# Filler matmuls on the TensorEngine queue through the tail between the attention steps and the expert slots

A Trainium2 kernel in raw Bass, reviewed for correctness before it was run.

## The reference

~~~python
import numpy as np
import jax
import jax.numpy as jnp
def _softmax(x, axis=-1):
    return jax.nn.softmax(x, axis=axis)
def _gelu(x):
    return jax.nn.gelu(x, approximate=True)
def _silu(x):
    return jax.nn.silu(x)
def _sigmoid(x):
    return jax.nn.sigmoid(x)
def _layernorm(x, axis=-1, eps=1e-05):
    m = jnp.mean(x, axis=axis, keepdims=True)
    v = jnp.var(x, axis=axis, keepdims=True)
    return (x - m) / jnp.sqrt(v + eps)
def _scatter_add(tgt, idx, src, axis=0):
    return tgt.at[idx].add(src)
def _segment_sum(src, seg, n):
    return jax.ops.segment_sum(src, seg, n)
kernel_name = 'mk_audio_tower_d2_tok_audfeat1024_r4_10583d'
def setup_inputs(seed: int=0):
    np.random.seed(seed)
    _w = jnp.asarray
    def _rec_inputs():
        import jax
        import jax.numpy as jnp
        _rk = jax.random.key(seed)
        x = 7.22013e-05 + 1.00017 * jax.random.normal(jax.random.fold_in(_rk, 1), (64, 64, 256), jnp.float32)
        return x
    x = _rec_inputs()
    def _L0_tok_setup():
        import jax, jax.numpy as jnp
        import numpy as np
        PATCH_LEN = 16
        STRIDE = 8
        D_MODEL = 256
        def _patchify(x):
            B, V, T = x.shape
            pad = jnp.broadcast_to(x[:, :, -1:], (B, V, STRIDE))
            xp = jnp.concatenate([x, pad], axis=-1)
            L = (T + STRIDE - PATCH_LEN) // STRIDE + 1
            idx = jnp.arange(L)[:, None] * STRIDE + jnp.arange(PATCH_LEN)[None, :]
            patches = xp[:, :, idx]
            patches = jnp.transpose(patches, (0, 2, 1, 3))
            return patches.reshape(B, L, V * PATCH_LEN)
        key = jax.random.key(seed)
        k0, k1, k2, k3, k4 = jax.random.split(key, 5)
        B, V, T = (32, 64, 1024)
        c_in = V * PATCH_LEN
        x = jax.random.normal(k0, (B, V, T), dtype=jnp.float32)
        s1 = 1.0 / np.sqrt(c_in)
        s2 = 1.0 / np.sqrt(D_MODEL)
        W1 = jax.random.uniform(k1, (c_in, D_MODEL), jnp.float32, -s1, s1)
        b1 = jax.random.uniform(k2, (D_MODEL,), jnp.float32, -s1, s1)
        W2 = jax.random.uniform(k3, (D_MODEL, D_MODEL), jnp.float32, -s2, s2)
        b2 = jax.random.uniform(k4, (D_MODEL,), jnp.float32, -s2, s2)
        return {'x': x, 'W1': W1, 'b1': b1, 'W2': W2, 'b2': b2}
    _L0_tok_all = _L0_tok_setup()
    _L0_tok_in = {k: v for k, v in _L0_tok_all.items() if k in ('W1', 'b1', 'W2', 'b2')}
    del _L0_tok_all
    def _L0_attn_setup():
        import jax, jax.numpy as jnp
        import numpy as np
        B, S, H, NH = (2, 512, 256, 16)
        HD = H // NH
        SCALE = HD ** (-0.5)
        EPS = 1e-05
        def _weight_quant(w):
            scale = 1.0 / jnp.clip(jnp.mean(jnp.abs(w)), 1e-05)
            wq = jnp.clip(jnp.round(w * scale), -1.0, 1.0) / scale
            return w + jax.lax.stop_gradient(wq - w)
        def _act_quant(x):
            scale = 127.0 / jnp.clip(jnp.max(jnp.abs(x), axis=-1, keepdims=True), 1e-05)
            y = jnp.clip(jnp.round(x * scale), -128.0, 127.0) / scale
            return x + jax.lax.stop_gradient(y - x)
        def _bitlinear(x, w):
            mu = jnp.mean(x, axis=(1, 2), keepdims=True)
            var = jnp.var(x, axis=(1, 2), keepdims=True)
            x_norm = (x - mu) * jax.lax.rsqrt(var + EPS)
            return _act_quant(x_norm) @ _weight_quant(w).T
        key = jax.random.key(seed)
        kx, k1, k2, k3, k4 = jax.random.split(key, 5)
        x = jax.random.normal(kx, (B, S, H), dtype=jnp.float32)
        init = 0.02
        w_q = jax.random.normal(k1, (H, H), dtype=jnp.float32) * init
        w_k = jax.random.normal(k2, (H, H), dtype=jnp.float32) * init
        w_v = jax.random.normal(k3, (H, H), dtype=jnp.float32) * init
        w_o = jax.random.normal(k4, (H, H), dtype=jnp.float32) * init
        return {'x': x, 'w_q': w_q, 'w_k': w_k, 'w_v': w_v, 'w_o': w_o}
    _L0_attn_all = _L0_attn_setup()
    _L0_attn_in = {k: v for k, v in _L0_attn_all.items() if k in ('w_q', 'w_k', 'w_v', 'w_o')}
    del _L0_attn_all
    def _L0_ffn_setup():
        import jax, jax.numpy as jnp
        import numpy as np
        EXPERT_NUM = 8
        CAPACITY = 100
        key = jax.random.key(seed)
        k1, k2, k3 = jax.random.split(key, 3)
        B, S, H, E = (8, 512, 256, EXPERT_NUM)
        x = jax.random.normal(k1, (B, S, H), dtype=jnp.float32)
        w_gate = jax.random.normal(k2, (H, E), dtype=jnp.float32) * 0.02
        w_expert = jax.random.normal(k3, (H, H), dtype=jnp.float32) * 0.02
        b_expert = jnp.zeros((H,), dtype=jnp.float32)
        return {'x': x, 'w_gate': w_gate, 'w_expert': w_expert, 'b_expert': b_expert}
    _L0_ffn_all = _L0_ffn_setup()
    _L0_ffn_in = {k: v for k, v in _L0_ffn_all.items() if k in ('w_gate', 'w_expert', 'b_expert')}
    del _L0_ffn_all
    def _L1_attn_setup():
        import jax, jax.numpy as jnp
        import numpy as np
        B, L, D = (2, 2048, 256)
        key = jax.random.key(seed)
        ks = jax.random.split(key, 6)
        x = jax.random.normal(ks[0], (B, L, D), dtype=jnp.float32)
        mag = jnp.abs(jax.random.normal(ks[1], (D,), dtype=jnp.float32))
        ang = (2.0 * np.pi * jnp.arange(D) / D).astype(jnp.float32)
        phazor_real = mag * jnp.cos(ang)
        phazor_imag = mag * jnp.sin(ang)
        phazor_init_real = jax.random.normal(ks[2], (D,), dtype=jnp.float32)
        phazor_init_imag = jax.random.normal(ks[3], (D,), dtype=jnp.float32)
        last_conv_real = jax.random.normal(ks[4], (D,), dtype=jnp.float32)
        last_conv_imag = jax.random.normal(ks[5], (D,), dtype=jnp.float32)
        return {'x': x, 'phazor_real': phazor_real, 'phazor_imag': phazor_imag, 'phazor_init_real': phazor_init_real, 'phazor_init_imag': phazor_init_imag, 'last_conv_real': last_conv_real, 'last_conv_imag': last_conv_imag}
    _L1_attn_all = _L1_attn_setup()
    _L1_attn_in = {k: v for k, v in _L1_attn_all.items() if k in ('phazor_real', 'phazor_imag', 'phazor_init_real', 'phazor_init_imag', 'last_conv_real', 'last_conv_imag')}
    del _L1_attn_all
    def _L1_ffn_setup():
        import jax, jax.numpy as jnp
        import numpy as np
        E = 8
        TOP_K = 2
        DIM = 256
        HID = 512
        key = jax.random.key(seed)
        k1, k2, k3, k4, k5 = jax.random.split(key, 5)
        s = 0.02
        x = jax.random.normal(k1, (2, 512, DIM), dtype=jnp.float32)
        Wg = jax.random.normal(k2, (DIM, E), dtype=jnp.float32) * s
        W1 = jax.random.normal(k3, (E, DIM, HID), dtype=jnp.float32) * s
        W2 = jax.random.normal(k4, (E, DIM, HID), dtype=jnp.float32) * s
        W3 = jax.random.normal(k5, (E, HID, DIM), dtype=jnp.float32) * s
        return {'x': x, 'Wg': Wg, 'W1': W1, 'W2': W2, 'W3': W3}
    _L1_ffn_all = _L1_ffn_setup()
    _L1_ffn_in = {k: v for k, v in _L1_ffn_all.items() if k in ('Wg', 'W1', 'W2', 'W3')}
    del _L1_ffn_all
    return {'x': x, 'L0_tok_W1': _L0_tok_in['W1'], 'L0_tok_b1': _L0_tok_in['b1'], 'L0_tok_W2': _L0_tok_in['W2'], 'L0_tok_b2': _L0_tok_in['b2'], 'L0_attn_w_q': _L0_attn_in['w_q'], 'L0_attn_w_k': _L0_attn_in['w_k'], 'L0_attn_w_v': _L0_attn_in['w_v'], 'L0_attn_w_o': _L0_attn_in['w_o'], 'L0_ffn_w_gate': _L0_ffn_in['w_gate'], 'L0_ffn_w_expert': _L0_ffn_in['w_expert'], 'L0_ffn_b_expert': _L0_ffn_in['b_expert'], 'L1_attn_phazor_real': _L1_attn_in['phazor_real'], 'L1_attn_phazor_imag': _L1_attn_in['phazor_imag'], 'L1_attn_phazor_init_real': _L1_attn_in['phazor_init_real'], 'L1_attn_phazor_init_imag': _L1_attn_in['phazor_init_imag'], 'L1_attn_last_conv_real': _L1_attn_in['last_conv_real'], 'L1_attn_last_conv_imag': _L1_attn_in['last_conv_imag'], 'L1_ffn_Wg': _L1_ffn_in['Wg'], 'L1_ffn_W1': _L1_ffn_in['W1'], 'L1_ffn_W2': _L1_ffn_in['W2'], 'L1_ffn_W3': _L1_ffn_in['W3']}
def reference(x, L0_tok_W1, L0_tok_b1, L0_tok_W2, L0_tok_b2, L0_attn_w_q, L0_attn_w_k, L0_attn_w_v, L0_attn_w_o, L0_ffn_w_gate, L0_ffn_w_expert, L0_ffn_b_expert, L1_attn_phazor_real, L1_attn_phazor_imag, L1_attn_phazor_init_real, L1_attn_phazor_init_imag, L1_attn_last_conv_real, L1_attn_last_conv_imag, L1_ffn_Wg, L1_ffn_W1, L1_ffn_W2, L1_ffn_W3):
    import jax
    import jax.numpy as jnp
    def _L0_tok_ref(x, W1, b1, W2, b2):
        import jax, jax.numpy as jnp
        import numpy as np
        PATCH_LEN = 16
        STRIDE = 8
        D_MODEL = 256
        def _patchify(x):
            B, V, T = x.shape
            pad = jnp.broadcast_to(x[:, :, -1:], (B, V, STRIDE))
            xp = jnp.concatenate([x, pad], axis=-1)
            L = (T + STRIDE - PATCH_LEN) // STRIDE + 1
            idx = jnp.arange(L)[:, None] * STRIDE + jnp.arange(PATCH_LEN)[None, :]
            patches = xp[:, :, idx]
            patches = jnp.transpose(patches, (0, 2, 1, 3))
            return patches.reshape(B, L, V * PATCH_LEN)
        p = _patchify(x)
        h = jax.nn.relu(jnp.einsum('blc,cd->bld', p, W1) + b1)
        out = jnp.einsum('bld,de->ble', h, W2) + b2
        return out
    def _L0_attn_ref(x, w_q, w_k, w_v, w_o):
        import jax, jax.numpy as jnp
        import numpy as np
        B, S, H, NH = (2, 512, 256, 16)
        HD = H // NH
        SCALE = HD ** (-0.5)
        EPS = 1e-05
        def _weight_quant(w):
            scale = 1.0 / jnp.clip(jnp.mean(jnp.abs(w)), 1e-05)
            wq = jnp.clip(jnp.round(w * scale), -1.0, 1.0) / scale
            return w + jax.lax.stop_gradient(wq - w)
        def _act_quant(x):
            scale = 127.0 / jnp.clip(jnp.max(jnp.abs(x), axis=-1, keepdims=True), 1e-05)
            y = jnp.clip(jnp.round(x * scale), -128.0, 127.0) / scale
            return x + jax.lax.stop_gradient(y - x)
        def _bitlinear(x, w):
            mu = jnp.mean(x, axis=(1, 2), keepdims=True)
            var = jnp.var(x, axis=(1, 2), keepdims=True)
            x_norm = (x - mu) * jax.lax.rsqrt(var + EPS)
            return _act_quant(x_norm) @ _weight_quant(w).T
        bsz, seq_len, hidden = x.shape
        q = _bitlinear(x, w_q).reshape(bsz, seq_len, NH, HD).transpose(0, 2, 1, 3)
        k = _bitlinear(x, w_k).reshape(bsz, seq_len, NH, HD).transpose(0, 2, 1, 3)
        v = _bitlinear(x, w_v).reshape(bsz, seq_len, NH, HD).transpose(0, 2, 1, 3)
        scores = jnp.einsum('bhqd,bhkd->bhqk', q, k) * SCALE
        attn = jax.nn.softmax(scores, axis=-1)
        out = jnp.einsum('bhqk,bhkd->bhqd', attn, v)
        out = out.transpose(0, 2, 1, 3).reshape(bsz, seq_len, hidden)
        return _bitlinear(out, w_o)
    def _L0_ffn_ref(x, w_gate, w_expert, b_expert):
        import jax, jax.numpy as jnp
        import numpy as np
        EXPERT_NUM = 8
        CAPACITY = 100
        B, S, H = x.shape
        E, C = (EXPERT_NUM, CAPACITY)
        hs = x.reshape(-1, H)
        logits = hs @ w_gate
        probs = jax.nn.softmax(logits, axis=1)
        best = jnp.argmax(probs, axis=1)
        mask = jax.nn.one_hot(best, E, dtype=jnp.int32)
        gate = jnp.sum(probs * mask.astype(probs.dtype), axis=1)
        locations = jnp.cumsum(mask, axis=0) - 1
        mask = mask * (locations < C).astype(jnp.int32)
        loc_sum = jnp.sum(locations * mask, axis=1)
        new_gates = gate[:, None] * mask.astype(probs.dtype)
        loc_oh = jax.nn.one_hot(loc_sum, C, dtype=probs.dtype)
        combine = new_gates[:, :, None] * loc_oh[:, None, :]
        dispatch = (combine != 0).astype(hs.dtype)
        dispatched = jnp.einsum('tec,th->ech', dispatch, hs).reshape(E * C, H)
        expert_out = dispatched @ w_expert + b_expert
        combined = combine.reshape(-1, E * C) @ expert_out
        return combined.reshape(B, S, H)
    def _L1_attn_ref(x, phazor_real, phazor_imag, phazor_init_real, phazor_init_imag, last_conv_real, last_conv_imag):
        import jax, jax.numpy as jnp
        import numpy as np
        B, L, D = (2, 2048, 256)
        b, length, dim = x.shape
        dtype = x.dtype
        ph = jnp.exp(-(phazor_real * phazor_real + phazor_imag * phazor_imag)) * jnp.exp(1j * jnp.arctan2(phazor_imag, phazor_real))
        prog = jnp.power(ph[None, :], jnp.arange(length)[:, None])
        pinit = phazor_init_real + 1j * phazor_init_imag
        filt = prog * pinit[None, :]
        filt_fft = jnp.fft.fft(filt, n=2 * length, axis=0)
        x_fft = jnp.fft.fft(x.astype(jnp.complex64), n=2 * length, axis=1)
        conv = jnp.fft.ifft(filt_fft[None, :, :] * x_fft, axis=1)[:, :length, :]
        last = (last_conv_real + 1j * last_conv_imag)[None, None, :]
        conv_with_past = conv + last * prog[None, :, :] * ph[None, None, :]
        return conv_with_past.real.astype(dtype)
    def _L1_ffn_ref(x, Wg, W1, W2, W3):
        import jax, jax.numpy as jnp
        import numpy as np
        E = 8
        TOP_K = 2
        DIM = 256
        HID = 512
        B, T, C = x.shape
        xf = x.reshape(-1, C)
        logits = xf @ Wg
        top_w, top_i = jax.lax.top_k(logits, TOP_K)
        top_w = jax.nn.softmax(top_w, axis=-1)
        one_hot = jax.nn.one_hot(top_i, E, dtype=xf.dtype)
        combine = jnp.einsum('nk,nke->ne', top_w, one_hot)
        h = jnp.einsum('nc,ech->enh', xf, W1)
        g = jnp.einsum('nc,ech->enh', xf, W2)
        y = jnp.einsum('enh,ehc->enc', jax.nn.silu(h) * g, W3)
        out = jnp.einsum('enc,ne->nc', y, combine)
        return out.reshape(B, T, C)
    h = _L0_tok_ref(x, L0_tok_W1, L0_tok_b1, L0_tok_W2, L0_tok_b2)
    h = h + _L0_attn_ref(_layernorm(h, axis=-1), L0_attn_w_q, L0_attn_w_k, L0_attn_w_v, L0_attn_w_o)
    h = h + _L0_ffn_ref(_layernorm(h, axis=-1), L0_ffn_w_gate, L0_ffn_w_expert, L0_ffn_b_expert)
    h = h + _L1_attn_ref(_layernorm(h, axis=-1), L1_attn_phazor_real, L1_attn_phazor_imag, L1_attn_phazor_init_real, L1_attn_phazor_init_imag, L1_attn_last_conv_real, L1_attn_last_conv_imag)
    h = h + _L1_ffn_ref(_layernorm(h, axis=-1), L1_ffn_Wg, L1_ffn_W1, L1_ffn_W2, L1_ffn_W3)
    return h
_drawn_inputs = setup_inputs
def setup_inputs(seed=0):
    import zlib
    import numpy as np
    out = dict(_drawn_inputs(seed))
    spreads = {'L0_ffn_b_expert': (0.0, 0.411)}
    factors = {'L0_attn_w_q': 4.425,
     'L0_attn_w_k': 4.028,
     'L1_ffn_Wg': 7.398,
     'L1_ffn_W1': 6.893,
     'L1_ffn_W2': 6.738,
     'L1_ffn_W3': 6.773}
    for name, (base, spread) in spreads.items():
        noise = np.random.default_rng([zlib.crc32(name.encode()), seed]).standard_normal(out[name].shape)
        drawn = base * np.exp(spread * noise) if base else spread * noise
        out[name] = jnp.asarray(drawn.astype(out[name].dtype))
    for name, factor in factors.items():
        out[name] = (out[name] * factor).astype(out[name].dtype)
    return out
~~~

## The kernel before

This version passed the check below.

Parts that the change does not touch are left out, as marked.

~~~python
from contextlib import ExitStack
import concourse.bass as bass
from concourse import mybir
F32 = mybir.dt.float32
BF16 = mybir.dt.bfloat16
I32 = mybir.dt.int32
ALU = mybir.AluOpType
ACT = mybir.ActivationFunctionType
AX = mybir.AxisListType.X
def audio_tower_kernel(
    nc, x, W1, b1, W2, b2, w_q, w_k, w_v, w_o, w_gate, w_expert, b_expert,
    ph_re, ph_im, pi_re, pi_im, lc_re, lc_im, Wg, M1, M2, M3, out,
):
    P = 128
    B, V, T_IN = x.shape
    DM = W1.shape[1]
    CH = DM // P
    STRIDE = 8
    L = T_IN // STRIDE
    NTOK = B * L
    TILES = NTOK // P
    TS = 4
    STEPS = TILES // TS
    SB = B // STEPS
    SN = TS * P
    BT = P // L
    NH = 16
    HD = DM // NH
    DBLK = DM // 32
    VW = HD + 1
    E = w_gate.shape[1]
    DE = DM + E
    CAPACITY = 100
    HID = M1.shape[2]
    HC = HID // P
    EPS = 1e-5
    MAGIC = 12582912.0
    SLOTS = (2 * NTOK + E * (P - 1)) // P
    EARLY = 2 * TS
    FIRST = TILES - TS
    FULL_EARLY, FULL = ((2 * n * P - E * (P - 1) + P - 1) // P for n in (EARLY, FIRST))
    MORE = FULL - FULL_EARLY
    REST = SLOTS - FULL
    WHOLE = REST - E
    MIXED = FULL + E
    FAR = float(P * 1024)
    assert L == 32 and BT == TS and HD == 16 and STEPS == 4 and SLOTS % 2 == 1 and FULL % 2 == 1
    xs = nc.dram_tensor("mixture_rows_in", [NTOK, DM], F32, kind="Internal").ap()
    acc = nc.dram_tensor("mixture_rows_out", [NTOK + P, DM], F32, kind="Internal").ap()
# ... lines 50 to 52 left out
    with ExitStack() as ctx:
        def sb(name, shape, dt=F32):
            return ctx.enter_context(nc.sbuf_tensor(name, shape, dt))
        def sem(name):
            return ctx.enter_context(nc.semaphore(name))
        def part(t, lo, n):
# ... lines 59 to 62 left out
            return a[:, lo:lo + n]
        ident_b = sb("ident_b", [P, P], BF16)
        ident = sb("ident", [P, P])
        ones = sb("ones", [P, P])
# ... lines 67 to 80 left out
        WT = sb("WT", [P, CH, 4, DM], BF16)
        WE = sb("WE", [P, CH, DE])
        bias3 = sb("bias3", [P, 2, DM], BF16)
        Wgs = sb("Wgs", [P, CH, E])
        M1s = sb("M1s", [P, E, CH, HID])
# ... lines 86 to 90 left out
        H = sb("H", [P, TILES, DM])
        EO = sb("EO", [P, TS, DE])
# ... lines 93 to 102 left out
        QT = sb("QT", [P, TS, DBLK, 32])
        KT = sb("KT", [P, TS, DBLK, 64])
        Eb = sb("Eb", [P, 2, NH, 32])
        PT = sb("PT", [P, 2, NH, 32])
        O = [sb(f"O{u}", [P, TS, DM]) for u in range(2)]
        N3 = sb("N3", [P, TS, DM])
        xT3 = sb("xT3", [P, CH * SN])[:]
        RT = sb("RT", [P, CH * SN])[:]
        X4 = [part(m, 0, TS * DM).rearrange("p (t d) -> p t d", t=TS) for m in (Eb, PT, x1, vtok)]
        VX_W = BT * TS * NH * VW
# ... lines 113 to 117 left out
        RH = 3
# ... lines 119 to 160 left out
        SR = SB1
# ... lines 162 to 166 left out
        CT = sb("CT", [P, CH, L + 1])
        ST = sb("ST", [P, CH, L + 1])
# ... lines 169 to 190 left out
        psum = ctx.enter_context(nc.psum_tensor("psum", [P, 8, 512], F32))
# ... lines 192 to 206 left out
        g_decay = sem("g_decay")
        v_tile, v_dst, v_ssm_added = (sem(n) for n in "v_tile v_dst v_ssm_added".split())
        v_chain, v_ask, v_batch_in, v_xq_rows, v_batch_att, v_oq_rows = (
            sem(n) for n in "v_chain v_ask v_batch_in v_xq_rows v_batch_att v_oq_rows".split())
        v_att_added, v_norm2, v_scales, v_qk, v_less_max, v_probsT = (
            sem(n) for n in "v_att_added v_norm2 v_scales v_qk v_less_max v_probsT".split())
        v_att_rows, v_abs_sum, v_ternary, v_ssm_out, v_mask = (
            sem(n) for n in "v_att_rows v_abs_sum v_ternary v_ssm_out v_mask".split())
# ... lines 215 to 253 left out
        LAGS = range(6)
        A_LAG, B_LAG, C_LAG, D_LAG, N_LAG, S_LAG = LAGS
        SLOTS_OF_STEPS = STEPS + C_LAG
        @block.sync
        def _(sp):
# ... lines 259 to 302 left out
            for i in range(STEPS):
                sp.wait_ge(a_norm4, TS * (i + 1))
                sp.dma_start(xs_tiles[:, TS * i:TS * (i + 1), :], X4[i]).then_inc(d_xs[i], 16)
                sp.wait_ge(v_ssm_added, i + 1)
                sp.dma_start(acc_tiles[:, TS * i:TS * (i + 1), :], H[:, TS * i:TS * (i + 1), :]).then_inc(d_acc[i], 16)
            sp.wait_ge(d_deliver, 16 * MIXED)
# ... lines 309 to 313 left out
        def _(pool):
            gp = nc.gpsimd
            gp.iota(row_no[:], pattern=[[1, P]], base=0, channel_multiplier=0,
                    allow_small_or_imprecise_dtypes=True).then_inc(g_const, 1)
            for t, v in ((ident_b, 0.0), (ident, 0.0), (tri_b, 1.0), (batch_mean, 1.0 / L), (ones_e, 1.0),
                         (ones, 1.0), (ones_b, 1.0), (mhalf, -0.5), (mask2, 0.0), (zeros, 0.0)):
                gp.memset(t if t is zeros else t[:], v).then_inc(g_const, 1)
            gp.iota(rank_w[:], pattern=[[-1, E]], base=E, channel_multiplier=0,
                    allow_small_or_imprecise_dtypes=True).then_inc(g_const, 1)
            gp.iota(slot_no[:], pattern=[[1, SLOTS]], base=0, channel_multiplier=0,
                    allow_small_or_imprecise_dtypes=True).then_inc(g_const, 1)
            pool.wait_ge(g_const, 13)
            for t in (ident_b, ident):
                gp.affine_select(out=t[:], in_=t[:], compare_op=ALU.not_equal, fill=1.0, base=0,
                                 pattern=[[-1, P]], channel_multiplier=1).then_inc(g_const, 1)
# ... lines 329 to 338 left out
            gp.iota(row_p[:], pattern=[[0, 1]], base=0, channel_multiplier=1,
                    allow_small_or_imprecise_dtypes=True).then_inc(g_const, 1)
            gp.iota(tile_no[:], pattern=[[0, 2], [P, TILES]], base=P, channel_multiplier=0,
                    allow_small_or_imprecise_dtypes=True).then_inc(g_const, 1)
            gp.iota(unread[:], pattern=[[-NTOK, 2]], base=NTOK + P, channel_multiplier=1,
                    allow_small_or_imprecise_dtypes=True).then_inc(g_const, 1)
            gp.iota(expert_no[:], pattern=[[1, E]], base=0, channel_multiplier=0,
                    allow_small_or_imprecise_dtypes=True).then_inc(g_const, 1)
            asked = [0]
            def power(dst, src):
# ... lines 349 to 466 left out
        def _(act):
# ... lines 468 to 481 left out
            for n, v in enumerate((ph_re, ph_im, pi_re, pi_im, lc_re, lc_im)):
                act.dma_start(vec[:, n, :], v.rearrange("(c p) -> p c", p=P),
                              allow_slow_non_contiguous=True).then_inc(d_vec, 16)
            act.dma_start(b1c[:], b1.rearrange("(c p) -> p c", p=P), allow_slow_non_contiguous=True).then_inc(d_b, 16)
            act.dma_start(biases[:, 0, :], b2.partition_broadcast(P)).then_inc(d_b, 16)
            act.dma_start(biases[:, 1, :], b_expert.partition_broadcast(P)).then_inc(d_b, 16)
# ... lines 488 to 748 left out
        def _(dve):
# ... lines 750 to 776 left out
            dve.wait_ge(d_att, 64)
            v.tensor_reduce(wsum[:], wraw, AX, ALU.add, apply_absolute_value=True).then_inc(v_abs_sum, 1)
            dve.wait_ge(d_b, 48)
            hi, mid = bias_part[:, 0], bias_part[:, 1]
# ... lines 781 to 784 left out
            ln(v.tensor_copy(mid, bias_rest))
            ln(v.tensor_scalar(bias3[:], hi, ident[:, 0:1], None, ALU.mult))
            own()
            ln(v.tensor_tensor(bias_rest, bias_rest, mid, ALU.subtract))
            ln(v.scalar_tensor_tensor(bias3[:], mid, ident[:, 1:2], bias3[:], ALU.mult, ALU.add))
            own()
            v.scalar_tensor_tensor(bias3[:], bias_rest, ident[:, 2:3], bias3[:], ALU.mult, ALU.add).then_inc(v_biases, 1)
            dve.wait_ge(d_vec, 96)
            pr, pim = vec[:, 0, :], vec[:, 1, :]
# ... lines 794 to 893 left out
            def scales(S, rows, weights, signal, later=0):
                ln(v.tensor_reduce(S["am"][:], rows, AX, ALU.max, apply_absolute_value=True))
                answered(later)
                own()
# ... lines 898 to 1018 left out
            def ssm_added(i, S, rows):
# ... lines 1020 to 1022 left out
                for n_, r_ in enumerate(rows):
                    h_ = hh[:, w * n_:w * (n_ + 1)]
                    r = v.tensor_tensor(h_, h_, r_, ALU.add)
                r.then_inc(v_ssm_added, 1)
                dve.wait_ge(v_ssm_added, i + 1)
                norm_stats(S, lambda t_: H[:, TS * i + t_, :])
                ask_rstd(S)
# ... lines 1030 to 1065 left out
            def att_added(i):
                added = []
                for t_ in range(TS):
# ... lines 1069 to 1072 left out
                    if t_ < TS - 1:
                        added.append(ln(r))
                r.then_inc(v_att_added, 1)
                norm_stats(SD, lambda t_: H[:, TS * i + t_, :], added + [(v_att_added, i + 1)])
                ask_rstd(SD)
            def att_norm2(i):
# ... lines 1079 to 1098 left out
            def att_rows(i):
                dve.wait_ge(p_values, BT * (i + 1))
                wait(dve, p_norm2T, i - 1)
                HB = NH // 4
# ... lines 1103 to 1561 left out
        def _(pe):
            mm = nc.tensor.matmul
            tr = nc.tensor.transpose
            def layer1(i, c, lo=0, hi=STRIDE):
# ... lines 1566 to 1571 left out
                for n, r in list(enumerate(order))[lo:hi]:
# ... lines 1573 to 1577 left out
                    elif r == 0 and c == 0:
                        pe.wait_ge(a_sorted, i)
                    last = mm(bank[6 + c], W1s[:, r, P * c:P * (c + 1)],
                              xr[:, i % 2, r].rearrange("p b l -> p (b l)"),
                              start=(n == 0), stop=(n == STRIDE - 1))
                if hi == STRIDE:
                    last.then_inc(p_layer1, 1)
            def layer2(i):
# ... lines 1586 to 1589 left out
                for t in range(TS):
                    z = bank[6 + t // 2][:, DM * (t % 2):DM * (t % 2 + 1)]
                    for c in range(CH):
                        mm(z, h1T[:, c, P * t:P * (t + 1)], W2s[:, c, :], start=(c == 0), stop=False)
                    mm(z, ones_b[:], bias3[:, 0, :], start=False, stop=True).then_inc(p_layer2, 1)
            def scores(i, slot, batches):
                pe.wait_ge(a_k_masked, i + 1)
                wait(pe, a_norm2T, done(slot - 1, D_LAG))
                wait(pe, a_norm3T, done(slot - 1, N_LAG))
                for b in batches:
                    wait(pe, v_less_max, BT * i + b - 1)
                    for n in range(DBLK):
                        for t in range(TS):
                            last = mm(bank[b % 2][32 * t:32 * t + 32, 64 * n:64 * n + 64],
                                      QT[32 * b:32 * b + 32, t, n, :], KT[32 * b:32 * b + 32, t, n, :],
                                      start=True, stop=True)
                    last.then_inc(p_scores, 1)
            def values(i, slot, batches):
# ... lines 1608 to 1615 left out
                for h in range(NH):
                    w = TS * VW
                    for b in batches:
                        last = mm(bank[2 + h // 4][32 * b:32 * b + 32, w * (h % 4):w * (h % 4 + 1)],
                                  PT[:, b % 2, h, :], Vx[:, b, :, h, :], start=True, stop=True)
                last.then_inc(p_values, len(batches))
            def state_rows(i, z):
# ... lines 1623 to 1640 left out
            def logits(i, z):
                pe.wait_ge(a_norm4T, i + 1)
                for t in range(TS):
                    for c in range(CH):
                        last = mm(z[:, E * t:E * (t + 1)], x4T[i][:, c, P * t:P * (t + 1)],
                                  Wgs[:, c, :], start=(c == 0), stop=(c == CH - 1))
                last.then_inc(p_logits, 1)
            def places0(i, to):
# ... lines 1649 to 1651 left out
                here = TS * i
                mm(z, tri_b[:], mk[:, here:here + TS, :], start=True, stop=False)
                for n in range(here):
                    mm(z, ones_b[:], mk[:, n:n + 1, :].to_broadcast([P, TS, E]), start=False, stop=False)
                for t in range(TS - 1):
                    last = mm(z[:, t + 1:TS, :], ones_b[:], mk[:, here + t:here + t + 1, :].to_broadcast([P, TS - 1 - t, E]),
                              start=False, stop=(t == TS - 2))
                last.then_inc(p_places, 1)
            def att_mean(i):
                pe.wait_ge(v_batch_att, i + 1)
                mm(bank[3][:, 0:2 * TS], batch_mean[:], SD["bs"][:].rearrange("p a t -> p (a t)"),
                   start=True, stop=True).then_inc(p_batch_att, 1)
            def att_columns(i):
                pe.wait_ge(v_oq_rows, i + 1)
                for c in range(CH):
                    for t in range(TS):
                        last = tr(bank[3].bitcast(BF16)[:, SN * c + P * t:SN * c + P * (t + 1)],
                                  oq[:, t, P * c:P * (c + 1)], ident_b[:])
                last.then_inc(p_oqT, 1)
            def att_proj(i):
                pe.wait_ge(a_oqT, i + 1)
                for t in range(TS):
                    for c in range(CH):
                        last = mm(bank[6 + t // 2][:, DM * (t % 2):DM * (t % 2 + 1)], oqT[:, c, P * t:P * (t + 1)],
                                  WT[:, c, 3, :], start=(c == 0), stop=(c == CH - 1))
                    last.then_inc(p_proj, 1)
            def norm2_columns(i):
                pe.wait_ge(v_norm2, i + 1)
                for t in range(TS):
                    if i >= NORM2_ACT:
                        pe.wait_ge(a_norm2, TS * (i - NORM2_ACT) + t + 1)
                    for c in range(CH):
                        last = tr(bank[c][:, P * t:P * (t + 1)], O[i % 2][:, t, P * c:P * (c + 1)], ident[:])
                last.then_inc(p_norm2T, 1)
            def expert_rows(i, tiles=range(TS)):
                pe.wait_ge(a_norm2T, i + 1)
                pe.wait_ge(v_att_added, i + 1)
                for t in tiles:
                    wait(pe, a_expert, TS * i + t - 1)
                    z = bank[6 + t % 2]
                    mm(z[:, 0:DE], xT[:, 0, P * t:P * (t + 1)], WE[:, 0, :], start=True, stop=False)
                    mm(z[:, 0:DM], ones_b[:], bias3[:, 1, :], start=False, stop=False)
                    mm(z[:, 0:DE], xT[:, 1, P * t:P * (t + 1)], WE[:, 1, :], start=False, stop=True
                       ).then_inc(p_expert, 1)
            def batch_mean_in(i, slot):
                pe.wait_ge(v_batch_in, i + 1)
                wait(pe, v_att_rows, done(slot - 1, C_LAG))
                mm(bank[2][:, 0:TS], batch_mean[:], SB1["bs"][:, 0, :], start=True, stop=True).then_inc(p_batch_in, 1)
            def in_columns(i):
                if i == 0:
                    pe.wait_ge(a_ternaryT, CH)
                pe.wait_ge(v_xq_rows, i + 1)
                for c in range(CH):
                    for t in range(TS):
                        last = tr(bank[4].bitcast(BF16)[:, SN * c + P * t:SN * c + P * (t + 1)],
                                  xq[:, t, P * c:P * (c + 1)], ident_b[:])
                last.then_inc(p_xqT, 1)
            def qkv(i, slot):
                pe.wait_ge(a_xqT, i + 1)
                if slot < STEPS:
                    wait(pe, v_att_rows, done(slot, C_LAG))
                else:
                    wait(pe, a_oqT, done(slot, D_LAG))
                pe.wait_ge(v_xq_rows, i + 1)
                for t in range(TS):
                    wait(pe, a_qkv, TS * i + t - 1)
                    for c in range(CH):
                        mm(bank[(3, 5)[t % 2]], xqT[:, c, P * t:P * (t + 1)],
                           WT[:, c, 0:2, :].rearrange("p w d -> p (w d)"), start=(c == 0), stop=(c == CH - 1))
                    for c in range(CH):
                        last = mm(bank[(2, 4)[t % 2]][:, 0:DM], xqT[:, c, P * t:P * (t + 1)],
                                  WT[:, c, 2, :], start=(c == 0), stop=(c == CH - 1))
                    last.then_inc(p_qkv, 1)
            layer1(0, 0)
            pe.wait_ge(g_const, 19)
            pe.wait_ge(v_abs_sum, 1)
            mm(bank[2][:, 0:4], ones[:], wsum[:], start=True, stop=True).then_inc(p_abs_sum, 1)
            layer1(0, 1)
            layer2(0)
            pe.wait_ge(v_ternary, 1)
            for c in range(CH):
                for w in range(4):
                    for o in range(CH):
                        last = tr(bank[4 + c].bitcast(BF16)[:, DM * w + P * o:DM * w + P * (o + 1)],
                                  wter[:, w, o, P * c:P * (c + 1)], ident_b[:])
                last.then_inc(p_ternaryT, 1)
            layer1(1, 0, 0, 4)
            batch_mean_in(0, 1)
            layer1(1, 0, 4)
            layer1(1, 1, 0, 3)
            in_columns(0)
            layer1(1, 1, 3)
            qkv(0, 1)
            layer2(1)
            layer1(2, 0, 0, 3)
            scores(0, 2, range(0, 2))
            layer1(2, 0, 3, 6)
            batch_mean_in(1, 2)
            layer1(2, 0, 6)
            scores(0, 2, range(2, BT))
            layer1(2, 1, 0, 2)
            in_columns(1)
            layer1(2, 1, 2)
            values(0, 2, range(0, 2))
            layer2(2)
            values(0, 2, range(2, BT))
            qkv(1, 2)
            layer1(3, 0, 0, 5)
            pe.wait_ge(v_att_rows, 1)
            pe.wait_ge(a_qkv, TS * 2)
            att_mean(0)
            layer1(3, 0, 5)
            scores(1, 3, range(0, 2))
            layer1(3, 1, 0, 2)
            batch_mean_in(2, 3)
            layer1(3, 1, 2, 5)
            scores(1, 3, range(2, BT))
            layer1(3, 1, 5, 7)
            att_columns(0)
            layer1(3, 1, 7)
            in_columns(2)
            pe.wait_ge(a_hidden, CH * STEPS)
            att_proj(0)
            values(1, 3, range(0, 2))
            pe.wait_ge(v_att_added, 1)
            layer2(3)
            values(1, 3, range(2, BT))
            qkv(2, 3)
            wait(pe, v_less_max, BT * done(3, C_LAG))
            norm2_columns(0)
            pe.wait_ge(a_qkv, TS * 3)
            att_mean(1)
            pe.wait_ge(d_we, 48)
            pe.wait_ge(a_embed, STEPS)
            expert_rows(0)
            for slot in range(STEPS, SLOTS_OF_STEPS):
                iA, iB, iC, iD, iN, iS = (step_of(slot, lag) for lag in LAGS)
                if iN is not None and not (iN <= 1):
                    places0(iN, bank[6])
                if iB is not None:
                    batch_mean_in(iB, slot)
                if iN is not None and (iN <= 1):
                    places0(iN, bank[6])
                if iC is not None:
                    scores(iC, slot, range(0, 2))
                    scores(iC, slot, range(2, BT))
                if iD is not None:
                    att_columns(iD)
                if iB is not None:
                    in_columns(iB)
                if iD is not None:
                    wait(pe, a_expert, TS * done(slot - 1, D_LAG))
                    wait(pe, v_kept, done(slot, N_LAG))
                    att_proj(iD)
                if iB is not None:
                    qkv(iB, slot)
                if iC is not None:
                    values(iC, slot, range(0, 2))
                if iN is not None:
                    wait(pe, v_less_max, BT * done(slot, C_LAG))
                    wait(pe, a_norm2T, done(slot - 1, D_LAG))
                    norm3_columns(iN, bank[0:2])
                if iC is not None:
                    values(iC, slot, range(2, BT))
                if iD is not None:
                    wait(pe, v_less_max, BT * done(slot, C_LAG))
                    wait(pe, a_norm3T, done(slot, N_LAG))
                    norm2_columns(iD)
                    expert_rows(iD, range(0, 1))
                    if iC == 2:
                        pe.wait_ge(v_att_rows, 3)
                        att_mean(2)
                    expert_rows(iD, range(1, TS))
            def places2(n, lo, hi, counted, z):
                pe.wait_ge(v_mask2, n + 1)
                w = hi - lo + counted
                zt = z[:, 0:w * E].rearrange("p (t e) -> p t e", e=E)
                mm(zt, tri_b[:], mask2[:, lo:lo + w, :], start=True, stop=False)
                for t in range(lo + w - 1):
                    here = max(t + 1, lo)
                    last = mm(zt[:, here - lo:w, :], ones_b[:], mask2[:, t:t + 1, :].to_broadcast([P, lo + w - here, E]),
                              start=False, stop=(t == lo + w - 2))
                last.then_inc(p_places2, 1)
            def slot_tables(n, tiles, width, z):
                pe.wait_ge(a_part, n + 1)
                pe.wait_ge(v_tile, n + 1)
                for t in range(tiles):
                    pe.wait_ge(v_row, t // TS + 1)
                    for k in range(2):
                        last = mm(z[:, 0:2 * width], in_row[t // TS][:, k, t % TS, :],
                                  tables[n][:, k, t].rearrange("p w a -> p (w a)"),
                                  start=(t == 0 and k == 0), stop=(t == tiles - 1 and k == 1))
                last.then_inc(p_table, 1)
            def gate_columns(n, tiles, width, z):
                pe.wait_ge(v_gate_table, n + 1)
                for t in range(tiles):
                    for k in range(2):
                        last = mm(z[:, 0:3 * width], in_row[t // TS][:, k, t % TS, :],
                                  gate_table[n][:, k, t].rearrange("p w a -> p (w a)"),
                                  start=(t == 0 and k == 0), stop=(t == tiles - 1 and k == 1))
                last.then_inc(p_gate_table, 1)
            last = STEPS - 1
            pe.wait_ge(v_att_rows, STEPS)
            state_rows(0, bank[4:6])
            att_mean(last)
            pe.wait_ge(a_expert, TS * last)
            places0(2, bank[6])
            pe.wait_ge(v_ssm_added, 1)
            state_rows(1, bank[4:6])
            pe.wait_ge(a_norm3T, 2)
            pe.wait_ge(a_norm2T, last)
            norm4_columns(0, bank[0:2])
            logits(0, bank[2])
            att_columns(last)
            norm4_columns(1, bank[0:2])
            pe.wait_ge(v_kept, 3)
            att_proj(last)
            logits(1, bank[2][:, E * TS:])
            pe.wait_ge(v_ssm_added, 2)
            norm3_columns(2, bank[4:6])
            places2(0, 0, EARLY, 1, bank[2])
            norm2_columns(last)
            expert_rows(last, range(0, 2))
            slot_tables(0, EARLY, FULL_EARLY, bank[3])
            expert_rows(last, range(2, TS))
            pe.wait_ge(a_norm2T, STEPS)
            pe.wait_ge(a_norm3T, 3)
            pe.wait_ge(v_slot_expert, 1)
            pe.wait_ge(d_moe, 32)
            pe.wait_ge(d_m3, 16)
            slot_in = (d_fetch0, d_fetch1)
            def slot_rows(j, u, loads):
                pe.wait_ge(slot_in[u], loads)
                if isinstance(j, int) and j == 0:
                    pe.wait_ge(a_norm4T, 2)
                else:
                    pe.wait_ge(a_slotT, j)
                for c in range(CH):
                    last = tr(bank[0][:, P * c:P * (c + 1)], xrow[:, u, P * c:P * (c + 1)], ident[:])
                last.then_inc(p_slotT, 1)
            def slot_up(j, u):
                e = pe.value_load(exi[0:1, bass.ds(j, 1)], min_val=0, max_val=E - 1)
                pe.wait_ge(a_slotT, j + 1)
                for w, z, signal in ((M1s, bank[2], p_up_h), (M2s, bank[3], p_up_g)):
                    for c in range(CH):
                        last = mm(z, xrT[:, u, c, :], w[:, bass.ds(e, 1), c, :].rearrange("p a h -> p (a h)"),
                                  start=(c == 0), stop=(c == CH - 1))
                    last.then_inc(signal, 1)
            def slot_act(j, u):
                pe.wait_ge(v_gated, j + 1)
                if isinstance(j, int) and j == 10:
                    pe.wait_ge(v_gate_slot, 2)
                for c in range(HC):
                    last = tr(bank[4 + u][:, P * c:P * (c + 1)], sil[:, u, P * c:P * (c + 1)], ident[:])
                last.then_inc(p_actT, 1)
            def slot_down(j, u):
                e = pe.value_load(exi[0:1, bass.ds(j, 1)], min_val=0, max_val=E - 1)
                pe.wait_ge(a_actT, j + 1)
                if not (isinstance(j, int) and j < 1):
                    pe.wait_ge(a_slot_out, j)
                for c in range(HC):
                    last = mm(bank[6][:, 0:DM], actT[:, u, c, :],
                              M3s[:, bass.ds(e, 1), c, :].rearrange("p a d -> p (a d)"),
                              start=(c == 0), stop=(c == HC - 1))
                last.then_inc(p_down, 1)
            late = (bank[1], bank[7])
            def behind_act(j):
                if j == 3:
                    logits(2, bank[7])
                if j == 4:
                    places2(1, EARLY, FIRST, 1, bank[7])
                if j == 9:
                    gate_columns(1, FIRST, MORE, bank[4])
                if j == 11:
                    logits(3, bank[7])
                if j == 12:
                    places2(2, FIRST, TILES, 1, bank[1])
            def behind_up(j):
                if j == 0:
                    pe.wait_ge(v_gate_slot, 1)
                    pe.wait_ge(a_expert, TS * STEPS)
                    state_rows(2, late)
                if j == 1:
                    pe.wait_ge(v_ssm_added, 3)
                    places0(3, bank[1])
                if j == 2:
                    pe.wait_ge(v_kept, 4)
                    norm4_columns(2, late)
                if j == 4:
                    pe.wait_ge(v_ranked, 1)
                    norm3_columns(3, late)
                if j == 5:
                    pe.wait_ge(a_norm3T, STEPS)
                    slot_tables(1, FIRST, MORE, bank[7])
                if j == 8:
                    pe.wait_ge(v_src, 2)
                    state_rows(3, late)
                if j == 10:
                    pe.wait_ge(v_ssm_added, STEPS)
                    norm4_columns(3, late)
                if j == 15:
                    gate_columns(2, TILES, REST, bank[7])
            def slot_step(j, u, loads):
                slot_act(j, u)
                if isinstance(j, int):
                    behind_act(j)
                if not isinstance(j, int) or j + 2 < SLOTS:
                    slot_rows(j + 2, u, loads)
                if isinstance(j, int) and j == 14:
                    slot_tables(2, TILES, REST, bank[1])
                if isinstance(j, int) and j + 1 == FULL_EARLY:
                    pe.wait_ge(v_slot_expert, 2)
                if isinstance(j, int) and j + 1 == FULL:
                    pe.wait_ge(v_slot_expert, 3)
                if not isinstance(j, int) or j + 1 < SLOTS:
                    slot_up(j + 1, 1 - u)
                if isinstance(j, int):
                    behind_up(j)
                slot_down(j, u)
            slot_rows(0, 0, 16)
            gate_columns(0, EARLY, FULL_EARLY, bank[1])
            slot_up(0, 0)
            slot_rows(1, 1, 16)
            for j in range(FULL):
                slot_step(j, j % 2, 16 * ((j + 2) // 2 + 1))
            with pe.Fori(0, (REST - 2) // 2) as t:
                slot_step(2 * t + FULL, 1, 16 * t + 16 * ((FULL + 2) // 2 + 1))
                slot_step(2 * t + FULL + 1, 0, 16 * t + 16 * ((FULL + 3) // 2 + 1))
            for j in range(SLOTS - 2, SLOTS):
                slot_step(j, j % 2, None)
_INS = ['x', 'L0_tok_W1', 'L0_tok_b1', 'L0_tok_W2', 'L0_tok_b2', 'L0_attn_w_q', 'L0_attn_w_k', 'L0_attn_w_v',
        'L0_attn_w_o', 'L0_ffn_w_gate', 'L0_ffn_w_expert', 'L0_ffn_b_expert', 'L1_attn_phazor_real',
        'L1_attn_phazor_imag', 'L1_attn_phazor_init_real', 'L1_attn_phazor_init_imag', 'L1_attn_last_conv_real',
        'L1_attn_last_conv_imag', 'L1_ffn_Wg', 'L1_ffn_W1', 'L1_ffn_W2', 'L1_ffn_W3']
_OUTS = [((64, 32, 256), 'float32')]
def kernel(**inputs):
    import numpy as _np
    import concourse.bacc as _bacc
    from concourse import mybir as _mybir
    from concourse.bass_utils import run_bass_kernel_spmd as _run
    nc = _bacc.Bacc("TRN2", target_bir_lowering=False, num_devices=1)
    arrays, args = {}, []
    for name in _INS:
        a = _np.ascontiguousarray(inputs[name])
        arrays[f"in_{name}_dram"] = a
        args.append(nc.dram_tensor(f"in_{name}_dram", a.shape, _mybir.dt.from_np(a.dtype), kind="ExternalInput").ap())
    for i, (shape, dtype) in enumerate(_OUTS):
        dt = _mybir.dt.from_np(_np.dtype(dtype))
        args.append(nc.dram_tensor(f"out_{i}_dram", shape, dt, kind="ExternalOutput").ap())
    audio_tower_kernel(nc, *args)
    r = _run(nc, [arrays], core_ids=[0])
    got = tuple(r.results[0][f"out_{i}_dram"] for i in range(len(_OUTS)))
    return got[0]
~~~

## The change

The tail after the slot loop leaves the TensorEngine idle while VectorE and ScalarE finish sums, norms and masks, so its clock can fall back to the slow state. A helper `keep_busy(n, z)` issues `n` dummy 128x128x512 bf16 matmuls of `ident_b` against `bias3` into a PSUM bank that holds nothing still needed. Calls are placed in the known gaps. Two semaphore waits are issued earlier so that the filler runs at the right moment, and the real results are meant to stay unchanged.

~~~diff
--- before.py
+++ after.py
@@ -1849,29 +1849,40 @@
                         last = mm(z[:, 0:3 * width], in_row[t // TS][:, k, t % TS, :],
                                   gate_table[n][:, k, t].rearrange("p w a -> p (w a)"),
                                   start=(t == 0 and k == 0), stop=(t == tiles - 1 and k == 1))
                 last.then_inc(p_gate_table, 1)
+            def keep_busy(n, z):
+                for _ in range(n):
+                    mm(z, ident_b[:], bias3[:].rearrange("p a d -> p (a d)"), start=True, stop=True)
             last = STEPS - 1
             pe.wait_ge(v_att_rows, STEPS)
             state_rows(0, bank[4:6])
             att_mean(last)
             pe.wait_ge(a_expert, TS * last)
+            keep_busy(10, bank[2])
+            pe.wait_ge(v_ssm_added, 1)
+            keep_busy(10, bank[2])
             places0(2, bank[6])
             pe.wait_ge(v_ssm_added, 1)
             state_rows(1, bank[4:6])
             pe.wait_ge(a_norm3T, 2)
             pe.wait_ge(a_norm2T, last)
             norm4_columns(0, bank[0:2])
+            keep_busy(4, bank[2])
             logits(0, bank[2])
+            keep_busy(12, bank[6])
             att_columns(last)
             norm4_columns(1, bank[0:2])
             pe.wait_ge(v_kept, 3)
             att_proj(last)
             logits(1, bank[2][:, E * TS:])
             pe.wait_ge(v_ssm_added, 2)
+            keep_busy(8, bank[4])
             norm3_columns(2, bank[4:6])
             places2(0, 0, EARLY, 1, bank[2])
             norm2_columns(last)
+            pe.wait_ge(v_att_added, STEPS)
+            keep_busy(4, bank[6])
             expert_rows(last, range(0, 2))
             slot_tables(0, EARLY, FULL_EARLY, bank[3])
             expert_rows(last, range(2, TS))
             pe.wait_ge(a_norm2T, STEPS)
~~~

## The check

The check is the build for the chip, then a run in the instruction-level simulator with its race detector on. The run must end, and the outputs must be finite and agree with the reference within bounds. The ways it can end:

A. it passes
B. a data race: two accesses to the same memory (SBUF, PSUM or DRAM) that nothing orders, a PSUM bank conflict among them
C. a semaphore race: a wait that different increments can meet, or an increment or clear that is not ordered with a wait and can change what the wait sees
D. deadlock or hang: instructions wait on each other for ever, whether the build finds the cycle, the simulator stops, or the run times out
E. NaN or inf turns up in an output or on the way
F. wrong values: finite, but they differ from the reference by more than the check allows
G. a read of memory that was never written or still holds another tile's data, or an access out of bounds
H. the build refuses the kernel: no space, an operand or instruction that the hardware rules do not allow, or a check of the builder such as low-precision accumulation
I. the chip stops the program with an error

## The review, before the run

The filler reads `ident_b` and `bias3`, both bf16, finite and written only near the start. `bias3[:]` flattens to 2*256 = 512 columns, one full fp32 bank. Each filler is a closed group with `start=True, stop=True`. It increments no semaphore, so no count changes. What remains is whether each target bank is dead when the filler overwrites all of it.

**bank[2], 10 + 10 + 4 matmuls.** Earlier contents include `qkv`, `batch_mean_in` and `values` (banks 2 to 5). `pe.wait_ge(v_att_rows, STEPS)` precedes the filler, and the same wait already frees banks 3, 4 and 5 for `att_mean` and `state_rows`. The next use is `logits(0, bank[2])`, which opens its own groups with `start=(c == 0)`. No filler targets bank 2 after that. Safe.

**bank[4], 8 matmuls.** `state_rows(1, bank[4:6])` is consumed by `ssm_added(1)`. `pe.wait_ge(v_ssm_added, 2)` stands directly before the filler, and `norm3_columns(2, bank[4:6])` overwrites the bank afterwards. Safe.

**bank[6], last 4 matmuls.** `att_proj(last)` is read by `att_added(last)`. The new `pe.wait_ge(v_att_added, STEPS)` covers that read. `norm2_columns(last)` already depends on VectorE work past that point, so the earlier wait adds no cycle. Safe.

**bank[6], 12 matmuls after `logits(0, bank[2])`.** This place deserves the least trust. `places0(2, bank[6])` put the running expert counts of step 2 there: 4 tiles by 8 experts, 32 columns. VectorE reads them to decide which tokens are kept, and signals with `v_kept`.

The existing code protects that read with `pe.wait_ge(v_kept, 3)` before `att_proj(last)`, the next writer of bank 6. The loop does the same with `wait(pe, v_kept, done(slot, N_LAG))`. The filler sits before that wait, with `att_columns(last)` and `norm4_columns(1, ...)` still between them.

The waits visible between `places0(2)` and the filler are `v_ssm_added >= 1`, `a_norm3T >= 2`, `a_norm2T >= 3` and, inside `logits(0)`, `a_norm4T >= 1`. The first three concern earlier data. The last follows the norm of step 0, which needs `ssm_added(0)` and its reciprocal root, not the kept mask of step 2.

Only a hidden VectorE order, with the step 2 kept mask ahead of its part in norm4 of step 0, could order the read before the filler. Nothing shown does so.

If unordered, TensorE writes bank 6 on all quadrants while VectorE may be reading it. The Trainium skill's PSUM page treats such an overlap as a collision and requires a semaphore per bank and quadrant. If the write lands first, VectorE reads bias values instead of counts. The capacity test `< 100` would then keep tokens it should drop.

**The moved wait.** `pe.wait_ge(v_ssm_added, 1)` now precedes `places0(2)`. It deadlocks if VectorE consumes `p_places` of step 2 before it runs `ssm_added(0)`. `state_rows(0)` is already issued, so `ssm_added(0)` has its input. Placing ten fillers after this wait suggests that it fires before `v_mask` reaches 3. The VectorE order is not shown, so a small risk remains.

**Written-bits and numerics.** The filler clears the bits of the whole bank, but no accumulation group is open in it. `att_proj`, `expert_rows`, `logits` and `norm3_columns` all start afresh. No filler value reaches an output except through the bank 6 hazard.

**Build rules.** The output is [128, 512] fp32 in one bank with matching bf16 operands, the same shape as the existing `qkv` matmul. Accepted.

A 0.29, B 0.54, C 0.01, D 0.08, E 0.01, F 0.05, G 0.01, H 0.01, I 0.00

Forecast: B

## The result

The version failed with a data race.

~~~text
PsumBankConflict: PSUM bank conflict (core 0): DVE READ(psum) and the earlier PE WRITE(psum) both use PSUM bank 6, partitions 0-31, and nothing orders them: the earlier instruction is PE instruction #1217 and engine DVE is only synchronized with PE instructions through #1193. Two engines may not access one 2048-byte PSUM bank within the same 32-partition quadrant at the same time, reads included and whether or not their bytes overlap (here partitions 0-127 on PE and 0-127 on DVE): the bank is one single-ported RAM per partition and the hardware does not arbitrate. On trn2 the NEFF runs to completion and NRT reports TRAINIUM_NC_ERROR_TYPE_PSUM_COLLISION (NRT_EXEC_COMPLETED_WITH_ERR, code 1004), a colliding read can return corrupted data and a colliding Activation or DVE write is mostly dropped; measured for every pairing of a PE write, an Activation read or write and a DVE read or write in one block, clean across quadrants and across banks. Order the two with a semaphore wait, or put them on different banks. (neuron-cc's scheduler fences such pairs, in a pass concourse does not run; Tile serializes the accesses to each PSUM bank.)
Prior Instruction I-4362 :  PE Matmult out=[dt.float32@psum_set+3072:[[4096, 128], [1, 512]]] in=[dt.bfloat16@bias3_set:[[512, 128], [1, 512]], dt.bfloat16@ident_b_set:[[128, 128], [1, 128]]] start_tensor_calc=True stop_tensor_calc=True tile_size=(128, 128) tile_position=(0, 0) 
Current Instruction I-2364 : DVE TensorScalarPtr wait:S[p_places]>=3 out=[dt.float32@tmpT_set+128:[[256, 128], [1, 32]]] in=[dt.float32@psum_set+3072:[[4096, 128], [1, 32]], 100, dt.bfloat16@mask_b_set+64:[[128, 128], [1, 32]]] op0=AluOpType.is_le reverse0=False op1=AluOpType.mult reverse1=False apply_transpose=False is_tensor_scalar_addr=False is_scalar_tensor_tensor=True is_tensor_tensor_scan=False negate_second_output=False  update:S[v_kept]++1
~~~

## The repair

A later version passed the same check. Against the failing version:

~~~diff
--- before.py
+++ after.py
@@ -1863,19 +1863,19 @@
             keep_busy(10, bank[2])
             places0(2, bank[6])
             pe.wait_ge(v_ssm_added, 1)
             state_rows(1, bank[4:6])
             pe.wait_ge(a_norm3T, 2)
             pe.wait_ge(a_norm2T, last)
             norm4_columns(0, bank[0:2])
             keep_busy(4, bank[2])
             logits(0, bank[2])
-            keep_busy(12, bank[6])
+            keep_busy(12, bank[7])
             att_columns(last)
             norm4_columns(1, bank[0:2])
             pe.wait_ge(v_kept, 3)
             att_proj(last)
             logits(1, bank[2][:, E * TS:])
             pe.wait_ge(v_ssm_added, 2)
             keep_busy(8, bank[4])
             norm3_columns(2, bank[4:6])
             places2(0, 0, EARLY, 1, bank[2])
~~~

## Why

**The fault.** One added line causes it: `keep_busy(12, bank[6])`, placed right after `logits(0, bank[2])`. At that point bank 6 still holds the result of `places0(2, bank[6])`, the running expert counts of step 2. The line that guards those counts, `pe.wait_ge(v_kept, 3)`, comes later in the TensorE queue, just before `att_proj(last)`.

**Reading the message.**
- The prior instruction is a PE matmul whose inputs are `bias3` and `ident_b`, with an output of 128 partitions by 512 columns at element 3072. Since 3072 = 6 × 512, this is a filler filling all of bank 6.
- The current instruction is a DVE operation that waits for `p_places` ≥ 3. It reads 32 columns (4 tiles × 8 experts) from the same address, compares them with 100, multiplies by `mask_b` from element 64 = 2 × 32, and raises `v_kept`. That is the kept mask of step 2.

**Which filler.** Two calls write bank 6. The other, `keep_busy(4, bank[6])`, stands after `pe.wait_ge(v_kept, 3)` in code order, so the step 2 read has finished before it starts. That leaves the call of twelve. The repair changes only that call, and the check then passes.

**Order of events.**
1. TensorE finishes `places0(2, bank[6])` and raises `p_places` to 3. From there VectorE is allowed to read bank 6, but it takes the instruction only when its own queue reaches it.
2. TensorE goes on through `state_rows(1, ...)`, `norm4_columns(0, ...)`, four fillers into bank 2, and `logits(0, ...)`. No wait there brings the kept mask's completion back to TensorE; the tool says that nothing orders the pair.
3. The fillers write bank 6. In this run a filler came before the read.
4. VectorE reads. It is known to be behind PE only through #1193, and the filler is #1217, so the check stops.

Before the change the same stretch held no writer of bank 6. The first one was `att_proj(last)`, behind the wait.

**What the read would have returned.** The filler opens with `start=True` and computes the identity times `bias3`, which is `bias3` itself. The set-up code puts the bias parts on partitions 0 to 2 through columns 0 to 2 of `ident`; the other rows are zero. Every value is then well under 100, so no token of step 2 would be dropped. With 2048 tokens, 8 experts and a capacity of 100, tokens 1024 to 1535 should include many that are dropped. No run shows the resulting output, because the check stopped at the conflict.

**The repair.** `keep_busy(12, bank[7])` removes the write from the bank with live counts, and it is a cure. `places0(2, bank[6])` uses bank 6 only. The last earlier contents of bank 7 came from `expert_rows` of step 2 (`bank[6 + t % 2]`), and `pe.wait_ge(a_expert, TS * last)` has already covered their evacuation. The next writer of bank 7 is `att_proj(last)`, on the same engine. The twelve fillers stay where they were.

The repair leaves the other fillers and the early waits on `v_ssm_added` and `v_att_added` as they were, and that version passes, so they are not part of this fault.

**Not settled.** Keeping bank 6 and moving the call to between `pe.wait_ge(v_kept, 3)` and `att_proj(last)` should also order it; not run.

## On a chip

Yes, when a filler overlaps or precedes the read, which nothing prevents. The Trainium skill's page "PSUM — Partial Sum Buffer" says that two engines on one bank and quadrant at once raise a collision, end the run with status 1004 and can give the reader wrong data. Even without overlap in time, a filler that lands first has replaced the counts, which follows from `start=True` in the code.

## The review in hindsight

The forecast was right in letter, line and mechanism. The deciding step was to name the next existing writer of bank 6, `att_proj(last)`, note that it waits on `pe.wait_ge(v_kept, 3)`, and observe that "The filler sits before that wait". Listing the waits between `places0(2)` and the filler, and finding none tied to the step 2 mask, completed it.

Two details are loose. The review gives the capacity test as `< 100`, which is the form in the reference; the instruction in the message uses `is_le` against 100. It also says that VectorE would read "bias values", where only partitions 0 to 2 of `bias3` hold any and the rest are zero. Neither changes the conclusion.

The heading "The moved wait" is also inexact: the change adds an earlier `pe.wait_ge(v_ssm_added, 1)` and keeps the old one. The 0.08 put on a deadlock there did not come true; the repaired version keeps both waits and passes.

## What to carry to other kernels

A dummy matmul is a real write to PSUM, here to a whole bank, so its target needs the same wait as any real writer. Find the last reader of that bank on each other engine and check that the wait for it stands above the filler. If the next real writer of the bank has a wait directly before it, a filler inserted above that wait is suspect. A producer's semaphore only lets the reader start; reusing the bank needs a wait from which the read's completion follows, or another bank whose reader has already been waited for.
